# A change to a kernel

A Trainium2 kernel in Tile. Each change is traced through the code before it is run; then its result is given, and at the end why.

## The inputs

From the reference program:

~~~python
kernel_name = 'mk_adaln_attn_ffn_d1_seqx_r8_38d985'
~~~

The reference program's inputs, by name, type and shape:

~~~text
x: float32 [128, 32, 512]
itok_B_0_15: int32 [128]
itok_B_3_7: int32 [128]
L0_cond_weights: float32 [16, 32, 32]
L0_attn_w_qkv: float32 [1536, 512]
L0_attn_q_ln_w: float32 [512]
L0_attn_q_ln_b: float32 [512]
L0_attn_k_ln_w: float32 [512]
L0_attn_k_ln_b: float32 [512]
L0_attn_w_out: float32 [512, 512]
L0_cond2_weight: float32 [8, 512, 512]
L0_ffn_gate_w: float32 [512, 8]
L0_ffn_up_w: float32 [512, 1024]
L0_ffn_down_w: float32 [1024, 512]
L0_ffn_fc1_w: float32 [512, 256]
L0_ffn_fc2_w: float32 [256, 512]
L0_ffn_expert_w: float32 [256, 256]
L0_ffn_ln_gamma: float32 [512]
L0_ffn_ln_beta: float32 [512]
~~~

## The kernel

This version passes the check below.

~~~python
from contextlib import ExitStack
import numpy as np
import concourse.bass as bass
import concourse.tile as tile
from concourse import mybir
from concourse.bass import ds, ts
from concourse.masks import make_identity
from concourse._compat import with_exitstack
F32 = mybir.dt.float32
I32 = mybir.dt.int32
AF = mybir.ActivationFunctionType
ALU = mybir.AluOpType
AX = mybir.AxisListType
P = 128
B, S, D = 128, 32, 512
H, HD = 32, 16
NT = B * S
NTILE = NT // P
SEQ = P // S
DC = D // P
HC = H // DC
HQ = HC // 2
INT = 1024
FC = INT // P
LAT = 256
LC = LAT // P
NE = 8
NA = 8
NCOND = 16
GRP = 2
ROUT = (0, NE + D // 2, NE + D)
CLIP = 8.0
EPS = 1e-5
NEG = -1.0e30
@with_exitstack
def adaln_attn_ffn(
    ctx: ExitStack,
    tc: tile.TileContext,
    x: bass.AP,
    cond: bass.AP,
    adapter: bass.AP,
    cond_w: bass.AP,
    w_qkvT: bass.AP,
    ln_cols: bass.AP,
    w_outT: bass.AP,
    adapt_w: bass.AP,
    gate_w: bass.AP,
    up_w: bass.AP,
    down_w: bass.AP,
    fc1T: bass.AP,
    fc2_w: bass.AP,
    expertT: bass.AP,
    gamma: bass.AP,
    beta: bass.AP,
    attn_bias: bass.AP,
    masks: bass.AP,
    out: bass.AP,
):
    nc = tc.nc
    const = ctx.enter_context(tc.tile_pool(name="const", bufs=1))
    ps = ctx.enter_context(tc.tile_pool(name="ps", bufs=8, space=bass.MemoryType.PSUM))
    def bank(name):
        return ps.tile([P, 512], F32, tag="ps", name=name)
    ident = const.tile([P, P], F32, name="ident")
    make_identity(nc, ident)
    eps = const.tile([P, 1], F32, name="eps")
    nc.gpsimd.memset(eps, EPS)
    cond_b = const.tile([P, NTILE], I32, name="cond_b")
    nc.sync.dma_start(
        out=cond_b, in_=cond.unsqueeze(1).broadcast_to([SEQ, S, NTILE])
    )
    msk = const.tile([P, SEQ + HC], F32, name="msk")
    nc.scalar.dma_start(out=msk, in_=masks)
    chan = const.tile([P, NTILE], I32, name="chan")
    for j in range(SEQ):
        nc.gpsimd.iota(
            chan[j * S : (j + 1) * S, :], pattern=[[0, NTILE]], base=0, channel_multiplier=1
        )
    rows = const.tile([P, NTILE], I32, name="rows")
    nc.vector.scalar_tensor_tensor(
        out=rows, in0=cond_b, scalar=float(S), in1=chan, op0=ALU.mult, op1=ALU.add
    )
    m_seq = msk[:, 0:SEQ]
    m_half = const.tile([P, HQ], F32, name="m_half")
    nc.vector.tensor_tensor(
        out=m_half, in0=msk[:, SEQ : SEQ + HQ], in1=msk[:, SEQ + HQ : SEQ + HC], op=ALU.add
    )
    ids = const.tile([1, B], I32, name="ids")
    wqkv_sb = const.tile([P, DC, 3 * D], F32, name="wqkv_sb")
    lnc = const.tile([P, 4, DC], F32, name="lnc")
    qaff = const.tile([P, 2, DC], F32, name="qaff")
    bias_sb = const.tile([P, H * S], F32, name="bias_sb")
    wout_sb = const.tile([P, DC, D], F32, name="wout_sb")
    rout_sb = const.tile([P, DC, ROUT[2]], F32, name="rout_sb")
    up_sb = const.tile([P, DC, INT], F32, name="up_sb")
    down_sb = const.tile([P, FC, D], F32, name="down_sb")
    gam_sb = const.tile([P, D], F32, name="gam_sb")
    bet_sb = const.tile([P, D], F32, name="bet_sb")
    xp = ctx.enter_context(tc.tile_pool(name="xp", bufs=7))
    wp = ctx.enter_context(tc.tile_pool(name="wp", bufs=8))
    w1 = ctx.enter_context(tc.tile_pool(name="w1", bufs=1))
    w2 = ctx.enter_context(tc.tile_pool(name="w2", bufs=2))
    hp = ctx.enter_context(tc.tile_pool(name="hp", bufs=FC + 2))
    sm = ctx.enter_context(tc.tile_pool(name="sm", bufs=4))
    dram = ctx.enter_context(tc.tile_pool(name="dram", bufs=2, space=bass.MemoryType.DRAM))
    tiles = {}
    pairs = {}
    exp_t = wp.tile([P, LC, LAT], F32, tag="adw", name="exp_t")
    nc.scalar.dma_start(out=exp_t, in_=expertT.rearrange("(c p) f -> p c f", p=P))
    fc2_t = wp.tile([P, LC, D], F32, tag="adw", name="fc2_t")
    nc.scalar.dma_start(out=fc2_t, in_=fc2_w.rearrange("(c p) f -> p c f", p=P))
    fc1_t = w2.tile([P, LC, D], F32, tag="hT2", name="fc1_t")
    e2 = w2.tile([P, LC, D], F32, tag="hT2", name="e2")
    def routed_inner(l):
        pe2 = bank(f"pe2_{l}")
        for m in range(LC):
            nc.tensor.matmul(
                pe2, lhsT=exp_t[:, m, ts(l, P)], rhs=fc2_t[:, m, :],
                start=(m == 0), stop=(m == LC - 1),
            )
        nc.scalar.copy(e2[:, l, :], pe2)
    def routed_outer(c):
        pro = bank(f"pro_{c}")
        for l in range(LC):
            for g in range(DC):
                nc.tensor.matmul(
                    pro[ts(g, S), :],
                    lhsT=fc1_t[:, l, g * P + c * S : g * P + (c + 1) * S], rhs=e2[:, l, :],
                    start=(l == 0), stop=(l == LC - 1),
                )
        nc.scalar.copy(rout_sb[:, c, NE:], pro)
    def rstd_of(mv, n, name):
        std = sm.tile([P, n], F32, tag=f"std{n}", name=f"std_{name}")
        nc.scalar.activation(std, mv[:, :, 1], AF.Sqrt, bias=eps)
        r = sm.tile([P, n], F32, tag=f"rstd{n}", name=f"rstd_{name}")
        nc.vector.reciprocal(r, std)
        return r
    def load(t):
        x_t = xp.tile([P, D], F32, tag="x", name=f"x_{t}")
        nc.sync.dma_start(out=x_t, in_=x[ts(t, P), :])
        cw = sm.tile([P, S], F32, tag="cw", name=f"cw_{t}")
        nc.gpsimd.indirect_dma_start(
            out=cw,
            out_offset=None,
            in_=cond_w,
            in_offset=bass.IndirectOffsetOnAxis(ap=rows[:, t : t + 1], axis=0),
        )
        tiles[t] = {"x": x_t, "cw": cw}
    last_adapter_dma = []
    def load_adapters(t, cue=None):
        loads, regs = nc.values_load_multi_w_load_instructions(
            ids[0:1, ts(t, SEQ)], engines=[mybir.EngineType.SP], min_val=0, max_val=NA - 1
        )
        for ins in loads if last_adapter_dma else ():
            tc.add_manual_dep(
                ins.ins, last_adapter_dma[-1].ins.name,
                mybir.DependencyInfo(
                    mybir.DependencyClass.NoSync, mybir.DependencyReason.DATA
                ),
                reason="registers",
            )
        halves = []
        for half in range(2):
            row = []
            for j in range(SEQ):
                w = wp.tile([P, 2, D], F32, tag="adw", name=f"adw_{t}_{half}_{j}")
                dma = nc.sync.dma_start(
                    out=w.rearrange("p c o -> p (c o)"),
                    in_=adapt_w[ds(regs[j], 1), half, :, :].rearrange("a p f -> (a p) f"),
                )
                if cue is not None:
                    tc.add_manual_dep(
                        dma.ins, cue.ins.name,
                        mybir.DependencyInfo(
                            mybir.DependencyClass.Sync, mybir.DependencyReason.DATA
                        ),
                        reason="cue",
                    )
                    cue = None
                last_adapter_dma[:] = [dma]
                row.append(w)
            halves.append(row)
        tiles[t]["adw"] = halves
    def blend(t):
        s = tiles[t]
        s["blk"] = w2.tile([P, SEQ, S], F32, tag="blk", name=f"blk_{t}")
        nc.gpsimd.tensor_tensor(
            out=s["blk"],
            in0=s["cw"].unsqueeze(1).broadcast_to([P, SEQ, S]),
            in1=m_seq.unsqueeze(2).broadcast_to([P, SEQ, S]),
            op=ALU.mult,
        )
    def mix(t):
        s = tiles[t]
        pxc = bank(f"pxc_{t}")
        for c in range(DC):
            nc.tensor.matmul(
                pxc[:, ts(c, P)], lhsT=s["x"][:, ts(c, P)],
                rhs=s["blk"].rearrange("p a b -> p (a b)"), start=True, stop=True,
            )
        s["xcT"] = w2.tile([P, DC, P], F32, tag="xcT", name=f"xcT_{t}")
        nc.scalar.copy(s["xcT"].rearrange("p c n -> p (c n)"), pxc)
    def project(t, i, chunks=range(DC)):
        s = tiles[t]
        if chunks[0] == 0:
            if i == 0:
                s["qk"] = w2.tile([P, 2, D], F32, tag="qk", name=f"qk_{t}")
                s["v"] = w2.tile([P, D], F32, tag="v", name=f"v_{t}")
                s["mv"] = sm.tile([P, 2, 2], F32, tag="mv2", name=f"mv_{t}")
            s["pp", i] = bank(f"pqkv_{t}_{i}")
        for c in chunks:
            nc.tensor.matmul(
                s["pp", i], lhsT=s["xcT"][:, c, :], rhs=wqkv_sb[:, c, ts(i, D)],
                start=(c == 0), stop=(c == DC - 1),
            )
        if chunks[-1] < DC - 1:
            return
        nc.vector.tensor_scalar(
            out=s["qk"][:, i, :] if i < 2 else s["v"], in0=s["pp", i],
            scalar1=-CLIP, scalar2=CLIP, op0=ALU.max, op1=ALU.min,
        )
        if i < 2:
            st = sm.tile([P, 6], F32, tag="st", name=f"st_{t}_{i}")
            nc.vector.bn_stats(out=st, in_=s["qk"][:, i, :])
            nc.vector.bn_aggr(out=s["mv"][:, i, :], in_=st)
    def normalise(t):
        s = tiles[t]
        r = rstd_of(s["mv"], 2, f"qk_{t}")
        for i in range(2):
            nc.vector.tensor_scalar(
                out=s["qk"][:, i, :], in0=s["qk"][:, i, :],
                scalar1=s["mv"][:, i, 0:1], scalar2=r[:, i : i + 1],
                op0=ALU.subtract, op1=ALU.mult,
            )
    last_flip = []
    def after(ins, first):
        tc.add_manual_dep(
            ins.ins, first.ins.name,
            mybir.DependencyInfo(mybir.DependencyClass.NoSync, mybir.DependencyReason.DATA),
            reason="order",
        )
    def swap(srcs, name):
        n = len(srcs)
        blocks = w1.tile([P, DC, n, DC, S], F32, tag=f"blocks{n}", name=f"blocks_{name}")
        out = w1.tile([P, SEQ, n, DC, S], F32, tag=f"T{n}", name=f"T_{name}")
        for k, src in enumerate(srcs):
            last_flip[:] = [nc.vector.transpose(
                out=blocks[:, :, k], in_=src.rearrange("p (c i d) -> p i c d", c=DC, i=DC)
            )]
        away = dram.tile([SEQ, S, DC, n * P], F32, tag=f"away{n}", name=f"away_{name}")
        nc.sync.dma_start(
            out=away.rearrange("j d i n -> (j d) (i n)"),
            in_=blocks.rearrange("p i k c n -> p (i k c n)"),
        )
        for i in range(DC):
            nc.sync.dma_start(
                out=out[ts(i, S)].rearrange("p j k c n -> p j (k c n)"),
                in_=away[:, :, i].rearrange("j d n -> d j n"),
            )
        return out
    def flat(src, name):
        pt = bank(f"pt_{name}")
        for c in range(DC):
            nc.tensor.transpose(pt[:, ts(c, P)], src[:, ts(c, P)], ident)
        return pt.rearrange("p (c j n) -> p j c n", c=DC, j=SEQ)
    def turn(t):
        s = tiles[t]
        if t < 2 * GRP:
            s["T"] = w1.tile([P, SEQ, 2, DC, S], F32, tag="T2", name=f"T_qk_{t}")
            s["raw"] = [flat(s["qk"][:, i, :], f"{t}_{i}") for i in range(2)]
        else:
            s["T"] = swap([s["qk"][:, i, :] for i in range(2)], f"qk_{t}")
            s["raw"] = [s["T"][:, :, i] for i in range(2)]
    def scale(t):
        s = tiles[t]
        q, k = s["T"][:, :, 0], s["T"][:, :, 1]
        s["kx"] = w1.tile([P, DC, SEQ, HQ, S], F32, tag="kx", name=f"kx_{t}")
        for c in range(DC):
            nc.scalar.activation(
                k[:, :, c], s["raw"][1][:, :, c], AF.Identity,
                bias=lnc[:, 3, c : c + 1], scale=lnc[:, 2, c : c + 1],
            )
            kx = nc.vector.tensor_tensor(
                out=s["kx"][:, c],
                in0=k[:, :, c].unsqueeze(2).broadcast_to([P, SEQ, HQ, S]),
                in1=m_half.unsqueeze(1).unsqueeze(3).broadcast_to([P, SEQ, HQ, S]),
                op=ALU.mult,
            )
            if c == 0 and last_flip:
                after(kx, last_flip[-1])
        for c in range(DC):
            nc.scalar.activation(
                q[:, :, c], s["raw"][0][:, :, c], AF.Identity,
                bias=qaff[:, 1, c : c + 1], scale=qaff[:, 0, c : c + 1],
            )
    def scores(t):
        s = tiles[t]
        s["s"] = w1.tile([P, H, S], F32, tag="s", name=f"s_{t}")
        banks = [bank(f"psc_{t}_{r}") for r in range(2)]
        for c in range(DC):
            for b in range(SEQ):
                for r in range(2):
                    rows_r = slice(r * P // 2, (r + 1) * P // 2)
                    nc.tensor.matmul(
                        banks[r][ts(b, S), ts(c, HQ * S)],
                        lhsT=s["T"][rows_r, b, 0, c],
                        rhs=s["kx"][rows_r, c, b].rearrange("p h k -> p (h k)"),
                        start=True, stop=True,
                    )
        for r in range(2):
            nc.vector.tensor_tensor(
                out=s["s"].rearrange("p (c r h) k -> p r c (h k)", c=DC, r=2)[:, r],
                in0=banks[r].rearrange("p (c n) -> p c n", c=DC),
                in1=bias_sb.rearrange("p (c r n) -> p r c n", c=DC, r=2)[:, r],
                op=ALU.add,
            )
    def exponent(t):
        s = tiles[t]
        mx = sm.tile([P, H], F32, tag="mx", name=f"mx_{t}")
        s["mx"] = nc.vector.tensor_reduce(out=mx, in_=s["s"], axis=AX.X, op=ALU.max)
        nc.gpsimd.tensor_tensor(
            out=s["s"], in0=s["s"], in1=mx.unsqueeze(2).broadcast_to([P, H, S]),
            op=ALU.subtract,
        )
        s_flat = s["s"].rearrange("p h k -> p (h k)")
        nc.scalar.activation(s_flat, s_flat, AF.Exp)
    def share(t):
        s = tiles[t]
        den = sm.tile([P, H], F32, tag="den", name=f"den_{t}")
        nc.vector.tensor_reduce(out=den, in_=s["s"], axis=AX.X, op=ALU.add)
        rden = sm.tile([P, H], F32, tag="rden", name=f"rden_{t}")
        nc.vector.reciprocal(rden, den)
        nc.gpsimd.tensor_tensor(
            out=s["s"], in0=s["s"], in1=rden.unsqueeze(2).broadcast_to([P, H, S]), op=ALU.mult
        )
    def flip(t):
        s = tiles[t]
        s["pT"] = w1.tile([P, H, S], F32, tag="pT", name=f"pT_{t}")
        nc.vector.transpose(
            out=s["pT"].rearrange("p h q -> p (h q)"),
            in_=s["s"].rearrange("p h k -> p (h k)"),
        )
    def spread(t):
        s = tiles[t]
        s["vx"] = []
        for half in range(2):
            vx = w2.tile([P, H // 2, SEQ, HD], F32, tag="vx", name=f"vx_{t}_{half}")
            nc.gpsimd.tensor_tensor(
                out=vx,
                in0=s["v"][:, ts(half, D // 2)].rearrange("p (h d) -> p h d", d=HD).unsqueeze(2)
                .broadcast_to([P, H // 2, SEQ, HD]),
                in1=m_seq.unsqueeze(1).unsqueeze(3).broadcast_to([P, H // 2, SEQ, HD]),
                op=ALU.mult,
            )
            s["vx"].append(vx)
    def weigh(t):
        s = tiles[t]
        po = bank(f"po_{t}")
        for h in range(H):
            nc.tensor.matmul(
                po[ts(h % 4, S), :].rearrange(
                    "p (e b i d) -> p e i b d", e=DC, b=SEQ, d=HD
                )[:, h // 8, h // 4 % 2],
                lhsT=s["pT"][:, h, :],
                rhs=s["vx"][h // (H // 2)][:, h % (H // 2)],
                start=True, stop=True,
            )
        s["aT"] = w1.tile([P, DC, SEQ, S], F32, tag="aT", name=f"aT_{t}")
        nc.vector.transpose(
            out=s["aT"].rearrange("p e b q -> p (e b q)"), in_=po
        )
    def attend(t):
        s = tiles[t]
        pw = bank(f"pw_{t}")
        for g in range(4):
            nc.tensor.matmul(
                pw, lhsT=s["aT"][:, g].rearrange("p b q -> p (b q)"), rhs=wout_sb[:, g, :],
                start=(g == 0), stop=(g == 3),
            )
        nc.vector.tensor_tensor(out=s["x"], in0=s["x"], in1=pw, op=ALU.add)
    def turn_x(t):
        s = tiles[t]
        if t < GRP:
            s["xT"] = w1.tile([P, SEQ, 1, DC, S], F32, tag="T1", name=f"T_x_{t}")[:, :, 0]
            nc.scalar.copy(s["xT"], flat(s["x"], f"{t}_x"))
        else:
            s["xT"] = swap([s["x"]], f"x_{t}")[:, :, 0]
        nc.gpsimd.tensor_tensor(out=s["x"], in0=s["x"], in1=bet_sb, op=ALU.add)
    def adapt(t):
        s = tiles[t]
        if t % GRP == 0:
            pairs[t // GRP] = {
                "hT": w2.tile([P, DC, GRP * P], F32, tag="hT2", name=f"hT2_{t}"),
                "acts": [],
            }
        pad = bank(f"pad_{t}")
        for j in range(SEQ):
            for c in range(DC):
                for g in range(DC):
                    nc.tensor.matmul(
                        pad[ts(g, S), ts(j, P)], lhsT=s["xT"][:, j, c],
                        rhs=s["adw"][c // 2][j][:, c % 2, ts(g, P)],
                        start=(c == 0), stop=(c == DC - 1),
                    )
        nc.vector.transpose(
            out=pairs[t // GRP]["hT"][:, :, ts(t % GRP, P)].rearrange(
                "p e (j n) -> p e j n", j=SEQ
            ),
            in_=pad.rearrange("p (j e d) -> p e j d", j=SEQ, d=S),
        )
    def route(t, half):
        s = tiles[t]
        hT = pairs[t // GRP]["hT"]
        n = ROUT[half + 1] - ROUT[half]
        pr = bank(f"pr_{t}_{half}")
        for c in range(DC):
            nc.tensor.matmul(
                pr[:, :n], lhsT=hT[:, c, ts(t % GRP, P)],
                rhs=rout_sb[:, c, ROUT[half] : ROUT[half + 1]],
                start=(c == 0), stop=(c == DC - 1),
            )
        if half == 0:
            top = sm.tile([P, 8], F32, tag="top", name=f"top_{t}")
            nc.vector.max(out=top, in_=pr[:, :NE])
            s["gs"] = sm.tile([P, 1], F32, tag="gs", name=f"gs_{t}")
            nc.vector.tensor_tensor(out=s["gs"], in0=top[:, 0:1], in1=top[:, 1:2], op=ALU.add)
            s["y"] = w2.tile([P, D], F32, tag="y", name=f"y_{t}")
            nc.scalar.activation(s["y"][:, : n - NE], pr[:, NE:n], AF.Copy, scale=s["gs"])
        else:
            nc.scalar.activation(s["y"][:, D - n :], pr[:, :n], AF.Copy, scale=s["gs"])
    def up(g, f):
        pair = pairs[g]
        pu = bank(f"pu_{g}_{f}")
        for c in range(DC):
            nc.tensor.matmul(
                pu[:, : GRP * P], lhsT=up_sb[:, c, ts(f, P)], rhs=pair["hT"][:, c, :],
                start=(c == 0), stop=(c == DC - 1),
            )
        a = hp.tile([P, GRP * P], F32, tag="act", name=f"act_{g}_{f}")
        nc.scalar.activation(a, pu[:, : GRP * P], AF.Relu)
        nc.gpsimd.tensor_tensor(out=a, in0=a, in1=a, op=ALU.mult)
        pair["acts"].append(a)
    def down(t, quarter):
        s = tiles[t]
        if quarter == 0:
            s["pd"] = bank(f"pd_{t}")
        for f in range(2 * quarter, 2 * quarter + 2):
            nc.tensor.matmul(
                s["pd"], lhsT=pairs[t // GRP]["acts"][f][:, ts(t % GRP, P)],
                rhs=down_sb[:, f, :], start=(f == 0), stop=(f == FC - 1),
            )
    def total(t):
        s = tiles[t]
        y = s["y"]
        nc.vector.tensor_tensor(out=y, in0=y, in1=s["pd"], op=ALU.add)
        st = sm.tile([P, 6], F32, tag="st", name=f"stf_{t}")
        nc.vector.bn_stats(out=st, in_=y)
        mv = s["mvf"] = sm.tile([P, 1, 2], F32, tag="mv1", name=f"mvf_{t}")
        nc.vector.bn_aggr(out=mv[:, 0, :], in_=st)
    def finish(t):
        s = tiles.pop(t)
        y, mv = s["y"], s["mvf"]
        r = rstd_of(mv, 1, f"f_{t}")
        nc.vector.scalar_tensor_tensor(
            out=y, in0=y, scalar=mv[:, 0, 0:1], in1=gam_sb, op0=ALU.subtract, op1=ALU.mult
        )
        nc.vector.scalar_tensor_tensor(
            out=y, in0=y, scalar=r, in1=s["x"], op0=ALU.mult, op1=ALU.add
        )
        eng = nc.sync if t >= NTILE - GRP else nc.gpsimd
        eng.dma_start(out=out[ts(t, P), :], in_=y)
    load(0)
    for cols in ((0, 1), (2,)):
        for c in range(DC):
            for i in cols:
                nc.sync.dma_start(
                    out=wqkv_sb[:, c, ts(i, D)], in_=w_qkvT[c * P : (c + 1) * P, ts(i, D)]
                )
    load(1)
    for l in range(LC):
        routed_inner(l)
    blend(0)
    blend(1)
    mix(0)
    for c in range(DC):
        for i in range(2):
            project(0, i, (c,))
    normalise(0)
    project(0, 2)
    nc.sync.dma_start(out=lnc, in_=ln_cols)
    nc.vector.tensor_scalar_mul(qaff, lnc[:, 0:2, :], float(HD) ** -0.5)
    nc.sync.dma_start(out=fc1_t, in_=fc1T.rearrange("(c p) f -> p c f", p=P))
    nc.sync.dma_start(out=bias_sb, in_=attn_bias)
    nc.sync.dma_start(out=ids, in_=adapter)
    load(2)
    for i in range(DC):
        nc.sync.dma_start(
            out=wout_sb[ts(i, S), :, :], in_=w_outT[:, i, :].rearrange("(e r) o -> r e o", r=S)
        )
    load_adapters(0)
    load(3)
    load(4)
    nc.sync.dma_start(out=bet_sb, in_=beta.broadcast_to([P, D]))
    for g in range(DC):
        nc.sync.dma_start(
            out=rout_sb[ts(g, S), :, :NE], in_=gate_w[:, g, :].rearrange("(e d) n -> d e n", d=S)
        )
    for g in range(DC):
        nc.sync.dma_start(
            out=up_sb[ts(g, S), :, :],
            in_=up_w[g * P : (g + 1) * P, :].rearrange("(e d) f -> d e f", d=S),
        )
    mix(1)
    project(1, 0)
    turn(0)
    scale(0)
    spread(0)
    project(1, 1)
    routed_outer(0)
    routed_outer(1)
    scores(0)
    exponent(0)
    normalise(1)
    routed_outer(2)
    routed_outer(3)
    turn(1)
    project(1, 2)
    blend(2)
    share(0)
    mix(2)
    project(2, 0)
    scale(1)
    flip(0)
    project(2, 1)
    weigh(0)
    spread(1)
    scores(1)
    attend(0)
    exponent(1)
    normalise(2)
    project(2, 2)
    turn_x(0)
    turn(2)
    blend(3)
    mix(3)
    project(3, 0)
    share(1)
    scale(2)
    adapt(0)
    flip(1)
    scores(2)
    exponent(2)
    load_adapters(1, tiles[2]["mx"])
    nc.sync.dma_start(out=down_sb, in_=down_w.rearrange("(c p) f -> p c f", p=P))
    nc.sync.dma_start(out=gam_sb, in_=gamma.broadcast_to([P, D]))
    project(3, 1)
    weigh(1)
    spread(2)
    blend(4)
    route(0, 0)
    normalise(3)
    attend(1)
    share(2)
    turn(3)
    scale(3)
    turn_x(1)
    flip(2)
    route(0, 1)
    def when(ok, step, *args):
        if ok:
            step(*args)
    for t in range(GRP, NTILE + GRP):
        here, ahead, two = t < NTILE, t + 1 < NTILE, t + 2 < NTILE
        g = t // GRP - 1
        def fill(i):
            if t % GRP == 0:
                up(g, i)
            else:
                down(g * GRP + i // 4, i % 4)
        when(t + 3 < NTILE, load, t + 3)
        when(here, weigh, t)
        when(t <= NTILE, adapt, t - 1)
        when(ahead, scores, t + 1)
        when(ahead, exponent, t + 1)
        if here:
            load_adapters(t, tiles[t + 1]["mx"] if ahead else None)
        when(t > GRP and t % GRP == 0, finish, t - GRP - 1)
        when(t > GRP, route, t - GRP, 0)
        when(two, mix, t + 2)
        fill(0)
        when(two, project, t + 2, 0)
        when(ahead, share, t + 1)
        when(two, project, t + 2, 1)
        when(ahead, flip, t + 1)
        when(two, normalise, t + 2)
        when(two, turn, t + 2)
        when(here, attend, t)
        when(here, turn_x, t)
        fill(1)
        fill(2)
        fill(3)
        when(t % GRP, total, g * GRP)
        when(ahead, project, t + 1, 2)
        when(ahead, spread, t + 1)
        when(t + 3 < NTILE, blend, t + 3)
        when(t % GRP, finish, g * GRP)
        when(two, scale, t + 2)
        when(t > GRP, route, t - GRP, 1)
        for i in range(4, 8):
            fill(i)
        when(t % GRP, total, g * GRP + 1)
    finish(NTILE - 1)
def _attn_bias():
    m = np.arange(1, H + 1, dtype=np.float32) * np.float32(8.0 / H)
    slopes = np.float32(1.0) / np.power(np.float32(2.0), m)
    pos = np.arange(S)
    rel = pos[None, :] - pos[:, None]
    one = np.where(
        rel[:, None, :] <= 0,
        slopes[None, :, None] * rel[:, None, :].astype(np.float32),
        np.float32(NEG),
    ).astype(np.float32)
    return np.tile(one.reshape(S, H * S), (SEQ, 1))
def _masks():
    p = np.arange(P)
    seq = (p[:, None] // S == np.arange(SEQ)[None, :]).astype(np.float32)
    head = (p[:, None] // HD == np.arange(HC)[None, :]).astype(np.float32)
    return np.concatenate([seq, head], axis=1)
def kernel(
    x, itok_B_0_15, itok_B_3_7, L0_cond_weights, L0_attn_w_qkv, L0_attn_q_ln_w, L0_attn_q_ln_b,
    L0_attn_k_ln_w, L0_attn_k_ln_b, L0_attn_w_out, L0_cond2_weight, L0_ffn_gate_w, L0_ffn_up_w,
    L0_ffn_down_w, L0_ffn_fc1_w, L0_ffn_fc2_w, L0_ffn_expert_w, L0_ffn_ln_gamma, L0_ffn_ln_beta,
):
    import concourse.bacc as bacc
    from concourse.bass_utils import run_bass_kernel_spmd
    cols = np.stack(
        [np.asarray(a).reshape(DC, P).T
         for a in (L0_attn_q_ln_w, L0_attn_q_ln_b, L0_attn_k_ln_w, L0_attn_k_ln_b)],
        axis=1,
    )
    ad = np.asarray(L0_cond2_weight).transpose(0, 2, 1).reshape(NA, 2, 2, P, D)
    ad = ad.transpose(0, 1, 3, 2, 4).reshape(NA, 2, P, 2 * D)
    wo = np.asarray(L0_attn_w_out).T.reshape(H // 4, 4, HD, D)
    wo = wo.transpose(0, 2, 1, 3).reshape(P, 4, D)
    ins = {
        "x": np.asarray(x).reshape(NT, D),
        "cond": np.asarray(itok_B_0_15).reshape(NTILE, SEQ).T,
        "adapter": np.asarray(itok_B_3_7).reshape(1, B),
        "cond_w": np.asarray(L0_cond_weights).reshape(NCOND * S, S),
        "w_qkvT": np.asarray(L0_attn_w_qkv).T,
        "ln_cols": cols,
        "w_outT": wo,
        "adapt_w": ad,
        "gate_w": np.asarray(L0_ffn_gate_w).reshape(DC, P, NE).transpose(1, 0, 2),
        "up_w": np.asarray(L0_ffn_up_w),
        "down_w": np.asarray(L0_ffn_down_w),
        "fc1T": np.asarray(L0_ffn_fc1_w).T,
        "fc2_w": np.asarray(L0_ffn_fc2_w),
        "expertT": np.asarray(L0_ffn_expert_w).T,
        "gamma": np.asarray(L0_ffn_ln_gamma).reshape(1, D),
        "beta": np.asarray(L0_ffn_ln_beta).reshape(1, D),
        "attn_bias": _attn_bias(),
        "masks": _masks(),
    }
    nc = bacc.Bacc("TRN2", target_bir_lowering=False, num_devices=1)
    arrays, args = {}, []
    for name, a in ins.items():
        a = np.ascontiguousarray(a)
        arrays[f"in_{name}"] = a
        args.append(
            nc.dram_tensor(f"in_{name}", a.shape, mybir.dt.from_np(a.dtype), kind="ExternalInput").ap()
        )
    out = nc.dram_tensor("out", (NT, D), F32, kind="ExternalOutput").ap()
    with tile.TileContext(nc) as tc:
        adaln_attn_ffn(tc, *args, out)
    r = run_bass_kernel_spmd(nc, [arrays], core_ids=[0])
    return r.results[0]["out"].reshape(B, S, D)
~~~

## The check

Each version is built for the chip and then run in the instruction-level simulator with its race detector on. The run must end, and the outputs must be finite and agree with the reference within bounds. A version can fail by a data race, a semaphore race, a deadlock, NaN or inf, wrong values, a read of memory that it has not written, or a refusal by the build. The simulator fills memory that was never written with NaN and refuses most reads of bytes that still belong to an earlier tile. Tile gives a tile its slot at its first write; tiles of one tag take their slots in the order in which the code first writes them, while other ready work may be reordered; a deadlock over slots is found when the kernel is built.

## Change 1, to the kernel above

~~~diff
--- before.py
+++ after.py
@@ -66,11 +66,10 @@
     eps = const.tile([P, 1], F32, name="eps")
     nc.gpsimd.memset(eps, EPS)
     cond_b = const.tile([P, NTILE], I32, name="cond_b")
-    nc.sync.dma_start(
+    nc.scalar.dma_start(
         out=cond_b, in_=cond.unsqueeze(1).broadcast_to([SEQ, S, NTILE])
     )
     msk = const.tile([P, SEQ + HC], F32, name="msk")
-    nc.scalar.dma_start(out=msk, in_=masks)
     chan = const.tile([P, NTILE], I32, name="chan")
     for j in range(SEQ):
         nc.gpsimd.iota(
@@ -105,10 +104,16 @@
     dram = ctx.enter_context(tc.tile_pool(name="dram", bufs=2, space=bass.MemoryType.DRAM))
     tiles = {}
     pairs = {}
+    idle = hp.tile([P, GRP * P], F32, tag="act", name="idle")[:, :P]
+    nc.vector.memset(idle, 1.0)
+    pi = bank("pi")
+    for i in range(14):
+        nc.tensor.matmul(pi[:, :P], lhsT=idle, rhs=idle, start=True, stop=True)
     exp_t = wp.tile([P, LC, LAT], F32, tag="adw", name="exp_t")
     nc.scalar.dma_start(out=exp_t, in_=expertT.rearrange("(c p) f -> p c f", p=P))
+    nc.scalar.dma_start(out=msk, in_=masks)
     fc2_t = wp.tile([P, LC, D], F32, tag="adw", name="fc2_t")
-    nc.scalar.dma_start(out=fc2_t, in_=fc2_w.rearrange("(c p) f -> p c f", p=P))
+    nc.sync.dma_start(out=fc2_t, in_=fc2_w.rearrange("(c p) f -> p c f", p=P))
     fc1_t = w2.tile([P, LC, D], F32, tag="hT2", name="fc1_t")
     e2 = w2.tile([P, LC, D], F32, tag="hT2", name="e2")
     def routed_inner(l):
@@ -486,6 +491,7 @@
         for i in range(2):
             project(0, i, (c,))
     normalise(0)
+    mix(1)
     project(0, 2)
     nc.sync.dma_start(out=lnc, in_=ln_cols)
     nc.vector.tensor_scalar_mul(qaff, lnc[:, 0:2, :], float(HD) ** -0.5)
@@ -510,7 +516,6 @@
             out=up_sb[ts(g, S), :, :],
             in_=up_w[g * P : (g + 1) * P, :].rearrange("(e d) f -> d e f", d=S),
         )
-    mix(1)
     project(1, 0)
     turn(0)
     scale(0)
@@ -524,10 +529,10 @@
     routed_outer(2)
     routed_outer(3)
     turn(1)
+    blend(2)
+    mix(2)
     project(1, 2)
-    blend(2)
     share(0)
-    mix(2)
     project(2, 0)
     scale(1)
     flip(0)
@@ -538,32 +543,32 @@
     attend(0)
     exponent(1)
     normalise(2)
+    blend(3)
+    mix(3)
     project(2, 2)
     turn_x(0)
     turn(2)
-    blend(3)
-    mix(3)
     project(3, 0)
     share(1)
     scale(2)
     adapt(0)
     flip(1)
+    weigh(1)
     scores(2)
     exponent(2)
     load_adapters(1, tiles[2]["mx"])
     nc.sync.dma_start(out=down_sb, in_=down_w.rearrange("(c p) f -> p c f", p=P))
     nc.sync.dma_start(out=gam_sb, in_=gamma.broadcast_to([P, D]))
     project(3, 1)
-    weigh(1)
     spread(2)
     blend(4)
+    attend(1)
+    normalise(3)
     route(0, 0)
-    normalise(3)
-    attend(1)
     share(2)
+    turn_x(1)
     turn(3)
     scale(3)
-    turn_x(1)
     flip(2)
     route(0, 1)
     def when(ok, step, *args):
@@ -578,8 +583,8 @@
             else:
                 down(g * GRP + i // 4, i % 4)
         when(t + 3 < NTILE, load, t + 3)
+        when(t <= NTILE, adapt, t - 1)
         when(here, weigh, t)
-        when(t <= NTILE, adapt, t - 1)
         when(ahead, scores, t + 1)
         when(ahead, exponent, t + 1)
         if here:
~~~

### Trace

1. Hunks, in order.
 - `cond_b` load goes from `nc.sync` to `nc.scalar`; the `msk` DMA leaves its place above `chan`.
 - New `idle` (tag "act", hp) with a memset; `pi` (tag "ps") with 14 matmuls; the `msk` DMA reappears after `exp_t`'s; `fc2_t` goes to `nc.sync`.
 - `mix(1)` moves before `project(0, 2)` (tags blk, xcT, ps) and leaves its old place.
 - `blend(2)`, `mix(2)` move before `project(1, 2)`; `blend(3)`, `mix(3)` before `project(2, 2)`.
 - `weigh(1)` moves before `scores(2)` (vx, pT, aT); `attend(1)` and `normalise(3)` come before `route(0, 0)`; `turn_x(1)` before `turn(3)` (T1).
 - In the loop, `adapt(t - 1)` comes before `weigh(t)`.

2. `cond_b`: int32 [128, 32], no cast, so a queue of the Activation engine can carry it. Its reader `rows` stays after it in the code, and Tile orders write before read. Closed by `in0=cond_b` standing below the DMA.

3. `msk`: who writes it before its first reader? After the change the code order is: `msk = const.tile([P, SEQ + HC], ...)`; four iotas into `chan`; `rows`; `m_seq = msk[:, 0:SEQ]`, only a view; then
`nc.vector.tensor_tensor(out=m_half, in0=msk[:, SEQ : SEQ + HQ], in1=msk[:, SEQ + HQ : SEQ + HC], op=ALU.add)`.
SEQ = 4, HC = 8, HQ = 4, so this reads columns 4..7 and 8..11 of the 12. The only write, `nc.scalar.dma_start(out=msk, in_=masks)`, now stands much later, after the pools open and after `exp_t`'s DMA.

4. Could the scheduler place that DMA ahead of the add? Dependencies follow the order in which the code makes accesses: a read followed by a write is a WAR pair, so the DMA must wait for the add and not the reverse. No second write of `msk` or recomputation of `m_half` is printed. The add therefore reads bytes of `msk` that nothing has written, and a tile has no slot before its first write. This is a read of never-written memory on every schedule, at the first vector work of the kernel. Were it to run, the NaN fill would go through `m_half` into `kx` and the scores.

5. `m_seq` in `blend` and in `spread`: those calls come after the moved DMA, so columns 0..3 are written in time. Only `m_half` is hit.

6. `idle` and `pi`: the memset writes columns 0..127 and the matmuls read exactly those. Output is 128 fp32 columns, 512 bytes of a 2 KiB bank, each with `start=True`. Act has FC + 2 = 10 slots and idle's accesses end before any `up`; `pi` frees its bank after matmul 14. No leak.

7. `fc2_t` on sync: 2-chunk fp32 load, readers in `routed_inner` after it. Tag adw has 8 slots: exp_t, fc2_t, then six of adw_0; the last two need the release by `routed_inner`, which precedes `load_adapters(0)` and depends on no later sync DMA.

8. xcT and blk, two slots each. `mix(1)` uses the second xcT slot while xcT_0 lives. xcT_2 needs `project(0, 2)`, which is earlier; xcT_3 needs `project(1, 2)`, also earlier. blk_2 needs `mix(0)`, blk_3 needs `mix(1)`: both are already in the code above.

9. `weigh(1)`: pT_1 comes from `flip(1)` on the line before it, vx_1 from `spread(1)`; the single aT slot was freed by `attend(0)`. `spread(2)` still follows it. `turn_x(1)` needs T1 back from `adapt(0)`, earlier. `turn(3)` leaves two raw banks until `scale(3)`, with eight available.

10. Loop: at t = 2, `adapt(1)` uses xT_1 and adw_1, both already traced; a middle trip t = 16 uses `swap` from trip 15 and `load_adapters(15)`; at t = 32 adapt(31) runs and weigh is skipped. `weigh(t)` needs aT freed by `attend(t - 1)` in the prior trip. No cycle appears.

11. Weighing: slot orders and queue changes hold. The one fault is certain and comes first: the `m_half` add is expected to read `msk` before its only writer, and the check should refuse that as an unwritten read. NaN downstream would be the secondary symptom.

Verdict before the run: it reads memory that it has not written, or goes out of bounds (chance of passing: 3 in 100).

### Result

The version read memory that it had not written, or went out of bounds.

~~~text
RuntimeError: Attempt to read data for sbuf tensor msk_70 (id: 9) accessed memory that's uninitialized
~~~

## Trying a fix

Steps 3 and 4 found this fault. The tensor `msk_70` in the message is the tile `msk`, and the uninitialized read is the `m_half` add. That add has to follow the moved load; moving it there keeps the change's queue order.

~~~diff
--- before.py
+++ after.py
@@ -81,8 +81,4 @@
     )
     m_seq = msk[:, 0:SEQ]
-    m_half = const.tile([P, HQ], F32, name="m_half")
-    nc.vector.tensor_tensor(
-        out=m_half, in0=msk[:, SEQ : SEQ + HQ], in1=msk[:, SEQ + HQ : SEQ + HC], op=ALU.add
-    )
     ids = const.tile([1, B], I32, name="ids")
     wqkv_sb = const.tile([P, DC, 3 * D], F32, name="wqkv_sb")
@@ -113,4 +109,8 @@
     nc.scalar.dma_start(out=exp_t, in_=expertT.rearrange("(c p) f -> p c f", p=P))
     nc.scalar.dma_start(out=msk, in_=masks)
+    m_half = const.tile([P, HQ], F32, name="m_half")
+    nc.vector.tensor_tensor(
+        out=m_half, in0=msk[:, SEQ : SEQ + HQ], in1=msk[:, SEQ + HQ : SEQ + HC], op=ALU.add
+    )
     fc2_t = wp.tile([P, LC, D], F32, tag="adw", name="fc2_t")
     nc.sync.dma_start(out=fc2_t, in_=fc2_w.rearrange("(c p) f -> p c f", p=P))
~~~

The add now follows the only write of `msk`, so Tile makes it wait for the load. Its one reader, `scale`, is first called much later, and `blend` also follows the load. No tile is added and no slot order changes. The remaining risk is a fault that the early stop hid, in the moved `mix`, `weigh` or `adapt` calls; their slots were recounted without finding a cycle. Chance of passing: 90 in 100.

The patched version passed the check.

The pass confirms that the add now reads loaded columns, and it shows no further fault behind the first; the patched version was not run on a chip. The patch cures the fault and adds no more order than the data needs. It gives up nothing of the change: the load keeps its new place. The other readers of `msk`, `blend` and `spread` through `m_seq`, already follow the load. The moved hunks passed together, so none is proven alone.

## Why change 1 failed

The rule is the check's own: no read of memory that was never written. Tile takes its dependencies from the order of accesses in the code, so a later write waits for an earlier read and never feeds it. In the first kernel the DMA stood directly after `msk` was created, ahead of the add.

A chip would be harmed too: `m_half` would be the sum of whatever SBUF held in those columns, and it multiplies `k` into `kx`, hence all scores (not run).

The trace in hindsight. The forecast was right. Step 4 decided it, by setting the write-after-read direction of the moved DMA against the add; step 3 gave the columns, which recount correctly. Step 7 recounts correctly too: exp_t and fc2_t plus eight adapter tiles make ten for 8 slots, so the last two need the release by `routed_inner`. Step 4 has one false aside: the add is not the first vector work in the code, since the `nc.vector.scalar_tensor_tensor` into `rows` stands above it; the verdict does not rest on this. Step 10 calls adw_1 "already traced", but no earlier step follows it; its eight tiles need the slots that `adapt(0)` releases, and that call stands above `load_adapters(1, tiles[2]["mx"])`. The failing version was built, and the build found no deadlock over slots; its run then stopped at `msk`, before any output could be compared. The patched version keeps all those hunks, with `adapt` ahead of `weigh` in the loop, and passes, which bears out their verdicts together but not each argument alone.

To carry over. When a load is moved later in a Tile kernel, list every read of its tile, including small setup arithmetic between the old and new places, and check that each still follows the write in code order.
